# A change to a kernel

A Trainium2 kernel in raw Bass. Each change is traced through the code before it is run; then its result is given, and at the end why.

## The inputs

The reference program's inputs, by name, type and shape:

~~~text
x: float32 [16, 64, 256]
ctx_768: float32 [16, 1024, 192]
L0_xattn_Wq: float32 [256, 256]
L0_xattn_bq: float32 [256]
L0_xattn_Wk: float32 [256, 192]
L0_xattn_bk: float32 [256]
L0_xattn_Wv: float32 [256, 192]
L0_xattn_bv: float32 [256]
L0_attn_w_qkv: float32 [256, 768]
L0_attn_ln_w: float32 [256]
L0_attn_w_proj: float32 [256, 256]
L0_ffn_gate_w: float32 [8, 256]
L0_ffn_w1: float32 [8, 256, 704]
L0_ffn_w2: float32 [8, 704, 256]
L0_ffn_w3: float32 [8, 256, 704]
L0_ffn_sw1: float32 [256, 384]
L0_ffn_sw2: float32 [384, 256]
L0_ffn_sw3: float32 [256, 384]
L1_xattn_Wq: float32 [256, 256]
L1_xattn_bq: float32 [256]
L1_xattn_Wkv: float32 [512, 192]
L1_xattn_bkv: float32 [512]
L1_xattn_Wo: float32 [256, 256]
L1_xattn_bo: float32 [256]
L1_attn_attention_mask: int32 [4, 512]
L1_attn_ln_attn_g: float32 [256]
L1_attn_ln_attn_b: float32 [256]
L1_attn_Wq: float32 [256, 256]
L1_attn_bq: float32 [256]
L1_attn_Wk: float32 [256, 256]
L1_attn_bk: float32 [256]
L1_attn_Wv: float32 [256, 256]
L1_attn_bv: float32 [256]
L1_attn_ln_conv_g: float32 [256]
L1_attn_ln_conv_b: float32 [256]
L1_attn_conv_w: float32 [256, 64, 4]
L1_attn_conv_b: float32 [256]
L1_attn_ln_boom_g: float32 [256]
L1_attn_ln_boom_b: float32 [256]
L1_attn_Wb: float32 [1024, 256]
L1_attn_bb: float32 [1024]
L1_attn_Wu: float32 [256, 1024]
L1_attn_bu: float32 [256]
L1_ffn_router_W: float32 [256, 8]
L1_ffn_router_b: float32 [8]
L1_ffn_W1: float32 [8, 256, 1024]
L1_ffn_b1: float32 [8, 1024]
L1_ffn_W2: float32 [8, 1024, 256]
L1_ffn_b2: float32 [8, 256]
L2_xattn_Wq: float32 [256, 512]
L2_xattn_Wk: float32 [192, 512]
L2_xattn_Wv: float32 [192, 512]
L2_xattn_Wo: float32 [512, 256]
L2_xattn_bo: float32 [256]
L2_attn_theta_log: float32 [128]
L2_attn_nu_log: float32 [128]
L2_attn_gamma_log: float32 [128]
L2_attn_B_re: float32 [128, 256]
L2_attn_B_im: float32 [128, 256]
L2_attn_C_re: float32 [256, 128]
L2_attn_C_im: float32 [256, 128]
L2_attn_D: float32 [256]
L2_ffn_Wg: float32 [256, 8]
L2_ffn_bg: float32 [8]
L2_ffn_W1: float32 [8, 256, 1024]
L2_ffn_W2: float32 [8, 256, 1024]
L2_ffn_W3: float32 [8, 1024, 256]
L3_xattn_Wq: float32 [256, 512]
L3_xattn_Wk: float32 [192, 512]
L3_xattn_Wv: float32 [192, 512]
L3_xattn_Wo: float32 [512, 256]
L3_xattn_bo: float32 [256]
L3_attn_in_proj_w: float32 [256, 1024]
L3_attn_conv_w: float32 [512, 1, 3]
L3_attn_conv_b: float32 [512]
L3_attn_x_proj_w: float32 [512, 544]
L3_attn_dt_proj_w: float32 [512, 512]
L3_attn_dt_proj_b: float32 [512]
L3_attn_out_proj_w: float32 [512, 256]
L3_attn_A_log: float32 [512, 16]
L3_attn_D_param: float32 [512]
L3_ffn_k0: bool [512, 1024]
L3_ffn_k1: bool [1024, 1024]
L3_ffn_k2: bool [1024, 256]
L3_ffn_s0: float32 []
L3_ffn_s1: float32 []
L3_ffn_s2: float32 []
~~~

## The kernel

This version passes the check below. Parts that the changes do not touch are left out, as marked.

~~~python
import concourse.bass as bass
from concourse import mybir
from contextlib import ExitStack
F32 = mybir.dt.float32
F32R = mybir.dt.float32r
U8 = mybir.dt.uint8
I32 = mybir.dt.int32
ALU = mybir.AluOpType
ACT = mybir.ActivationFunctionType
AX = mybir.AxisListType
P = 128
B, S, D = 16, 64, 256
T = B * S
NT = T // P
DC = D // P
SK, CC = 1024, 192
C1 = CC - P
KT = SK // P
HALF = 512
HT = NT // 2
EPS = 1e-5
# ... lines 22 to 32 stand in the diff
        self.gathered = [nc.alloc_semaphore(f"rows_gathered_{n}") for n in range(len(LANDINGS))]
# ... lines 34 to 38 left out
        self.slots_gathered = [nc.alloc_semaphore(f"slots_gathered_{n}") for n in range(len(LANDINGS))]
        self.slots_gathered_early = [nc.alloc_semaphore(f"early_slots_gathered_{n}") for n in range(2)]
        self.far = nc.alloc_semaphore("weights_of_later_stages")
# ... lines 42 to 51 left out
        for to, source in loads:
# ... lines 53 to 57 left out
class Stage:
    def __init__(self, chip):
        self.chip, self.nc = chip, chip.nc
        self.mine = list(chip.sets[chip.stages % 2])
        self.other = chip.sets[(chip.stages + 1) % 2]
        self.first = chip.stages == 0
        chip.stages += 1
        self.stack = ExitStack()
# ... lines 66 to 70 left out
    def sbuf(self, *shape, dtype=F32):
        self.chip.names = n = self.chip.names + 1
        return self.stack.enter_context(self.nc.sbuf_tensor(f"buf{n}", list(shape), dtype))
    def psum(self, *shape):
        self.chip.names = n = self.chip.names + 1
        return self.stack.enter_context(self.nc.psum_tensor(f"acc{n}", list(shape), F32))
    def sems(self, n):
        return [self.mine.pop() for _ in range(n)]
# ... lines 79 to 81 left out
        return self.stack.enter_context(self.nc.Block(no_gpsimd_drain=True))
# ... lines 83 to 87 left out
class Chain:
    def __init__(self, eng, sem, base=0):
        self.eng, self.sem, self.base, self.n = eng, sem, base, 0
    def link(self, ins):
        self.n += 1
        ins.then_inc(self.sem, 1)
        self.eng.wait_ge(self.sem, self.base + self.n)
class Statistics:
    def __init__(self, chip, st, src, twice=False, ahead=False):
        self.src, self.twice, self.n, self.ahead = src, twice, chip.norm, ahead
        self.measured, self.rooted = st.sems(2)
        self.raw = st.sbuf(P, NT, 6)
    def tile(self, dve, j):
        n = self.n
        if self.ahead and j == NT - 1:
            return
        dve.bn_stats(self.raw[:, j, :], self.src[:, j, :]).then_inc(self.measured, 1)
        dve.wait_ge(self.measured, 2 * j + 1)
        dve.bn_aggr(n.mv[:, j, :], self.raw[:, j, :]).then_inc(self.measured, 1)
# ... lines 107 to 115 left out
        c.link(dve.scalar_tensor_tensor(out=n.shift[:, :], in0=n.mv[:, :, 0], scalar=-1.0, in1=n.rstd[:, :],
                                        op0=ALU.mult, op1=ALU.mult))
# ... lines 118 to 123 left out
    def root(self, act):
        n = self.n
        if self.ahead:
            act.wait_ge(self.measured, 2)
            act.activation(n.std[:, 0:1], n.mv[:, 0, 1:2], ACT.Sqrt, bias=n.eps[:, 0:1])
            return
        act.wait_ge(self.measured, 2 * NT)
        act.activation(n.std[:, :], n.mv[:, :, 1], ACT.Sqrt, bias=n.eps[:, 0:1]).then_inc(self.rooted, 1)
        if self.twice:
            act.wait_ge(self.measured, 2 * NT + 3)
            act.activation(n.std[:, :], n.var[:, :], ACT.Sqrt, bias=n.eps[:, 0:1]).then_inc(self.rooted, 1)
class Ahead:
    def __init__(self, chip, st, statistics, keep, tiles):
        self.chip, self.statistics, self.keep, self.tiles = chip, statistics, keep, tiles
        self.links = 0
        self.rooted, self.inverted, self.normed, self.turned = st.sems(4)
        chip.normed_tiles = tiles
    def normalise(self, pool, tiles):
        n, s, at = self.chip.norm, self.statistics, slice(tiles.start, tiles.stop)
        pool.wait_ge(s.measured, 2 * tiles.stop)
        c = Chain(pool, self.rooted, self.links)
        c.link(pool.tensor_scalar(n.spread[:, at], n.mv[:, at, 1], EPS, None, ALU.add))
        c.link(pool.tensor_tensor(n.rstd[:, at], n.spread[:, at], n.minus_half[:, at], ALU.pow))
        self.links += c.n
        for j in tiles:
            pool.tensor_scalar(self.keep[:, j, :], s.src[:, j, :], n.mv[:, j, 0:1], n.rstd[:, j:j + 1],
                               ALU.subtract, ALU.mult).then_inc(self.normed, 1)
    def wait_normed(self, eng):
        eng.wait_ge(self.normed, self.tiles)
    def root(self, act, j):
        n = self.chip.norm
        act.wait_ge(self.statistics.measured, 2 * j + 2)
        act.activation(n.std[:, j:j + 1], n.mv[:, j, 1:2], ACT.Sqrt, bias=n.eps[:, 0:1]).then_inc(self.rooted, 1)
# ... lines 157 to 160 left out
    def scale(self, pool):
        n, s = self.chip.norm, self.statistics
        for j in range(self.tiles):
            pool.wait_ge(self.inverted, j + 1)
            pool.tensor_scalar(self.keep[:, j, :], s.src[:, j, :], n.mv[:, j, 0:1], n.rstd[:, j:j + 1],
                               ALU.subtract, ALU.mult).then_inc(self.normed, 1)
# ... lines 167 to 172 left out
    def copy(self, act, acc, dst, gain=None):
        act.wait_ge(self.turned, 1)
        for c in range(DC):
            if gain is None:
# ... lines 177 to 182 stand in the diff
        self.spread, self.minus_half = sb(P, NT), sb(P, NT)
        self.var, self.std, self.rstd, self.shift, self.rstd2, self.shift2 = (sb(P, NT) for _ in range(6))
def idle_products(chip, pe, acc, n):
    for _ in range(n):
# ... lines 187 to 192 stand in the diff
    def wait(self, eng, h):
        if not self.first:
# ... lines 195 to 201 left out
def normed_jobs(chip, src, keep, dst, ident, jobs, loads=(), gain=None, twice=False, sets=(), setup=None, early=None,
                at=None, then=None, nbanks=4, also=None, stats=None, own=None, each_half=None, rest_at=None, ahead=None, both=False):
# ... lines 204 to 213 stand in the diff
        done = {"act": act_done, "dve": dve_done, "steps": steps, "act_steps": act_steps}
        early, then, at = early or {}, then or {}, at or {}
        statistics = Statistics(chip, st, stats, ahead=ahead is not None) if stats is not None else None
        next_norm = Ahead(chip, st, statistics, ahead, NT - 1) if ahead is not None else None
# ... lines 218 to 226 stand in the diff
                for c in range(DC):
                    ins = pe.transpose(turned[c][j // HT][:, tile(j % HT)], keep[:, j, tile(c)], ident[:, :])
# ... lines 229 to 237 left out
        for _, _, _, on, _ in jobs:
            counts[on] += 1
            turn.append(counts[on])
        if rest_at is None:
            rest_at = next((i for i, job in enumerate(jobs) if job[0]), len(jobs))
        block = st.block()
        def to(c, h):
# ... lines 245 to 253 left out
        def _(sync):
            st.clear_other_set(sync)
            chip.load_far(sync, loads)
            if also is not None:
# ... lines 258 to 266 stand in the diff
                dve.wait_ge(last_rooted, 1)
                dve.reciprocal(rstd[:, first:NT], n.std[:, first:NT]).then_inc(last_measured, 1)
                dve.wait_ge(last_measured, 3)
            for j in by_vector:
                dve.tensor_scalar(keep[:, j, :], src[:, j, :], n.mv[:, j, 0:1], rstd[:, j:j + 1],
                                  ALU.subtract, ALU.mult).then_inc(dve_normed, 1)
            for buffer, value in sets:
                dve.memset(buffer, value).then_inc(cleared, 1)
            if "dve" in early:
                early["dve"](dve)
            if first and both:
                dve.wait_ge(features_turned, HT)
                dve.tensor_copy(to(1, 1), source(1, 1)).then_inc(dve_copied, 1)
            for h in range(0 if first else 2):
                dve.wait_ge(features_turned, 4 * h + 4)
                if gain is None:
                    dve.tensor_copy(to(1, h), source(1, h)).then_inc(dve_copied, 1)
                else:
                    dve.tensor_scalar(to(1, h), source(1, h), gain[:, 0, 1:2], gain[:, 1, 1:2], ALU.mult, ALU.add
# ... lines 286 to 296 stand in the diff
                if on == "dve":
                    dve.wait_ge(filled, i + 1)
                    write(dve, banks[i % nbanks][rows(r), 0:w]).then_inc(dve_done, 1)
# ... lines 300 to 303 left out
            if statistics:
# ... lines 305 to 316 stand in the diff
                    copy_by_act(act, c, 1).then_inc(act_copied, 1)
            for h in range(0 if first else 2):
                act.wait_ge(features_turned, 4 * h + 4)
# ... lines 320 to 329 stand in the diff
                if on == "act":
                    act.wait_ge(filled, i + 1)
                    write(act, banks[i % nbanks][rows(r), 0:w]).then_inc(act_done, 1)
            if "act" in then:
                then["act"](act, done)
            if next_norm:
                next_norm.wait_normed(act)
# ... lines 337 to 372 left out
def matmul_jobs(chip, jobs, loads, setup=None, nbanks=6, then=None, stats=None, twice=False, ahead=(), also=None, first=None,
                between=None):
    nc = chip.nc
    with Stage(chip) as st:
        banks = [st.psum(P, HALF) for _ in range(nbanks)]
        loaded, prepared, filled, act_done, dve_done, steps, act_steps, pool_steps = st.sems(8)
# ... lines 379 to 381 left out
        for _, _, on, _ in jobs:
            counts[on] += 1
            turn.append(counts[on])
        statistics = Statistics(chip, st, stats, twice=twice) if stats is not None else None
# ... lines 386 to 462 left out
def halves(h):
    return slice(h * HALF, (h + 1) * HALF)
# ... lines 465 to 468 left out
    def __init__(self, chip, sb, w):
        self.chip = chip
        self.par, self.restart = sb(P, 3), sb(P, S)
        self.tmp, self.scratch = sb(P, 8), sb(P, 2, S)
        self.cos, self.sin = sb(P, S + 1), sb(P, S + 1)
        self.drive_cos, self.drive_sin, self.minus_cos, self.minus_sin = (sb(P, S) for _ in range(4))
        self.loads = [(self.par[:, n:n + 1], w["L2_attn_" + x]) for n, x in enumerate(("theta_log", "nu_log", "gamma_log"))
                      ] + [(self.restart[:, :], w["L2_attn_restart"].partition_broadcast(P))]
        self.theta, self.rate, self.gamma, self.size = (self.tmp[:, n:n + 1] for n in range(4))
        self.steps = 0
    def exponents(self, act):
        chip, par = self.chip, self.par
# ... lines 481 to 484 left out
        act.activation(self.size, self.rate, ACT.Exp, scale=-1.0).then_inc(chip.lam_ready, 1)
# ... lines 486 to 530 left out
        sb = buffers(chip, es)
# ... lines 532 to 534 left out
        back = [sb(P, T) for _ in range(4)]
# ... lines 536 to 609 left out
    views, at = [], 0
# ... lines 611 to 623 left out
    def sb(*shape, dtype=F32):
        chip.names = n = chip.names + 1
        return es.enter_context(chip.nc.sbuf_tensor(f"buf{n}", list(shape), dtype))
    return sb
def tile(j):
    return slice(j * P, (j + 1) * P)
# ... lines 630 to 632 left out
def binary_mlp(chip, X, xn, xnT, ident, w, front, ahead):
    F = 1024
# ... lines 635 to 637 left out
        sb = buffers(chip, es)
# ... lines 639 to 766 left out
def conv_pool_mlp(chip, X, xn, xnT, ident, w, front, ahead):
    K, F = 4, 1024
# ... lines 769 to 772 left out
        sb = buffers(chip, es)
# ... lines 774 to 908 left out
        normed_jobs(chip, H, xn, aT, ident, [], gain=gains[:, 1], stats=H, ahead=xn, own=pooled,
                    then={"act": lambda act, done: work["act"](act)})
        g = sb(P, FC, T)
        jobs = []
# ... lines 913 to 917 left out
        normed_jobs(chip, H, xn, aT, ident, jobs, gain=gains[:, 2], rest_at=2)
        jobs = []
# ... lines 920 to 926 left out
        matmul_jobs(chip, jobs, [], stats=X, ahead=ahead)
E = 8
def peeled(eng, n, first=1, last=0):
# ... lines 930 to 937 left out
    jobs = []
# ... lines 939 to 944 left out
    normed_jobs(chip, X, xn, xnT, ident, jobs, loads=loads, both=True, then={"dve": lambda dve, done: chip.wait_far(dve)})
class Choice:
    def __init__(self, sb, logits, K):
        self.logits, self.K = logits, K
        self.by_expert, self.all_by_expert, self.upto = sb(P, K, E, NT), sb(P, E, NT), sb(P, E, NT)
        self.picks = self.by_expert[:, :, :, :].rearrange("p k e j -> p k j e")
        self.both = self.all_by_expert[:, :, :].rearrange("p e j -> p j e")
        self.hit, self.rest, self.ex, self.place = (sb(P, NT, E) for _ in range(4))
        self.part, self.top, self.best = sb(P, K, NT, E), sb(P, NT), sb(P, NT)
# ... lines 954 to 993 left out
    def shift(self, dve):
# ... lines 995 to 998 left out
    def weigh(self, c, dve, scale, over_all):
        K = self.K
# ... lines 1001 to 1012 left out
TILES = 26
def routing_tables(sb, w, first_rows=False):
# ... lines 1015 to 1019 left out
def routed_experts(chip, X, xn, xnT, ident, logits, K, tables, width, gated, loads_of, ahead, shared=None):
    nc = chip.nc
    by_products = shared is None
    bias = not gated
# ... lines 1024 to 1027 left out
    with ExitStack() as es:
        sb = buffers(chip, es)
        choice = Choice(sb, logits, K)
        tiles, base, grid = sb(P, E), sb(P, E), sb(P, TILES * E)
        behind, lower, tile_rows, descending, ascending, restart = (tables[n] for n in (
            "behind", "lower", "tile_rows", "descending", "ascending", "restart"))
# ... lines 1034 to 1040 stand in the diff
            c.link(dve.tensor_tensor(g, count.unsqueeze(2).broadcast_to(square),
                                     tile_rows[:, 0:E].unsqueeze(1).broadcast_to(square), ALU.is_gt))
            c.link(dve.tensor_reduce(tiles[:, :], g, AX.X, ALU.add))
# ... lines 1044 to 1061 left out
        with Stage(chip) as st:
# ... lines 1063 to 1065 left out
            rows_in = [st.sbuf(P, D) for _ in range(2)]
# ... lines 1067 to 1073 stand in the diff
            acc_down = [st.psum(P, D) for _ in range(2)]
            acc_turn = st.psum(P, DC, P)
            acc_route = st.psum(P, HALF)
            acc_pos, acc_count = acc_route[:, 0:NT * E], acc_route[:, NT * E:NT * E + E]
            up_in, down_in, row_in, written = st.sems(2), st.sems(2), st.sems(2), st.sems(2)
            steps, ranked, numbered, placed, tabled, shifted, exp_done = st.sems(7)
            scattered, gathered = chip.scattered, chip.gathered
            sent, layer = chip.moved * NT * 16, chip.routed
            chip.moved += K
            chip.routed += 1
            (padded, turned, taken_ready, up_filled, silu_done, hid_ready, down_filled, given_ready,
             rest_filled, rest_done, first_added, added, earlier_written, all_written) = st.sems(14)
            n_up, n_down = (UP, 2 if last < P else 1) if gated else (UP, 2)
            if shared:
# ... lines 1088 to 1094 stand in the diff
            def rounds_of(eng):
# ... lines 1096 to 1100 left out
            def wait_past(eng, sem, value):
# ... lines 1102 to 1151 left out
            def _(pool):
                pool.wait_ge(chip.rows_cleared, 32)
                pool.wait_ge(placed, 1)
                for j in range(NT):
                    for k in range(K):
                        pool.indirect_dma_start(chip.sent_rows, bass.IndirectOffsetOnAxis(row_int[:, k, j:j + 1], axis=0),
                                                xn[:, j, :], None).then_inc(scattered, 16)
# ... lines 1159 to 1170 stand in the diff
            def _(pe):
# ... lines 1172 to 1235 left out
                for i in rounds(pe, count):
                    for x in range(2):
# ... lines 1238 to 1241 left out
                            take(1, 0, 1)
# ... lines 1243 to 1250 stand in the diff
                    act.wait_ge(turned, n + 1)
                    wait_past(act, up_filled, (n - 1) * M)
                    act.copy(taken[x][:, :, :], acc_turn[:, :, :]).then_inc(taken_ready, 1)
# ... lines 1254 to 1265 left out
                for i in rounds(act, count):
                    for x in range(2):
# ... lines 1268 to 1281 left out
                        if gated:
                            act.wait_ge(down_filled, n + 1)
                            wait_past(act, written[x], i * 16)
                            act.copy(given[x][:, :], acc_down[x][:, :]).then_inc(given_ready, 1)
                        act.wait_ge(given_ready, n + 1)
                        act.dma_start(chip.done[bass.ds(n, 1)].rearrange("o p d -> (o p) d"), given[x][:, :]
                                      ).then_inc(written[x], 16)
# ... lines 1289 to 1295 stand in the diff
# ... lines 1296 to 1322 left out
                if shared:
                    for n in range(3, 4 * MS, 2):
                        combine(n)
                    for j in range(NT):
                        dve.wait_ge(rest_filled, 4 * MS + j + 1)
                        dve.tensor_tensor(X[:, j, :], X[:, j, :], acc_up[j % RING][:, 0:D], ALU.add
                                          ).then_inc(rest_done, 1)
# ... lines 1330 to 1335 stand in the diff
                for i in rounds(dve, count):
                    for x in range(2):
# ... lines 1338 to 1344 left out
                        else:
# ... lines 1346 to 1348 left out
                            dve.tensor_tensor(given[x][:, :], acc_down[x][:, :], b_dn[x][:, :], ALU.add
                                              ).then_inc(given_ready, 1)
                if K == 2:
# ... lines 1352 to 1369 stand in the diff
# ... lines 1370 to 1375 left out
        sb = buffers(chip, es)
# ... lines 1377 to 1395 left out
        sb = buffers(chip, es)
# ... lines 1397 to 1409 left out
class FirstExperts:
    HID = 1024
    def __init__(self, chip, sb, w):
        self.chip, self.w = chip, w
        self.W1, self.W2 = ([sb(P, DC, self.HID) for _ in range(2)] for _ in range(2))
        self.W3 = [sb(P, self.HID // P, D) for _ in range(2)]
# ... lines 1416 to 1420 left out
def capacity_experts(chip, X, xn, xnT, ident, w, front, ahead):
# ... lines 1422 to 1427 left out
    K = 2
    RING = 4
    with ExitStack() as es:
        sb = buffers(chip, es)
        gate, gb = front
        logits = sb(P, NT, E)
        choice = Choice(sb, logits, K)
        spill = sb(P, NT, E)
# ... lines 1436 to 1442 stand in the diff
# ... lines 1443 to 1458 left out
        with Stage(chip) as st:
# ... lines 1460 to 1462 left out
# ... lines 1463 to 1469 stand in the diff
            acc_turn = st.psum(P, DC, HALF // 2)
            acc_back = st.psum(HC, 2, D)
            acc_pos = st.psum(P, HALF)[:, 0:NT * E]
            up_in, down_in, row_in, written, written_early = (st.sems(2) for _ in range(5))
# ... lines 1474 to 1480 stand in the diff
# ... lines 1481 to 1505 left out
            def _(pool):
                pool.wait_ge(chip.slots_cleared, 48)
                pool.wait_ge(placed, 1)
                for j in range(NT):
# ... lines 1510 to 1512 left out
                    if j % 2:
                        pool.wait_ge(scattered, 16 * K * (j + 1))
                pool.wait_ge(found, 1)
                for k in (1, 0):
                    for x in range(2):
                        if k:
                            pool.wait_ge(written_early[x], (E - x) // 2 * 16)
# ... lines 1520 to 1526 stand in the diff
            def _(pe):
# ... lines 1528 to 1558 left out
                for e in range(E):
# ... lines 1560 to 1584 left out
                    for c in range(DC):
                        for k in range(M):
                            if c == 0:
                                pe.wait_ge(hid_ready, e * M + k + 1)
                            ins = pe.matmul(acc_down[:, c, 0:CAP], W3[x][:, k, tile(c)], hid[:, k, :],
# ... lines 1590 to 1597 stand in the diff
                    act.wait_ge(turned, e + 1)
                    if e >= 2:
                        act.wait_ge(up_filled, (e - 1) * M)
                    act.copy(taken[e % 2][:, :, :], acc_turn[:, :, 0:CAP]).then_inc(taken_ready, 1)
# ... lines 1602 to 1609 left out
                for e in range(E):
                    for m in range(M):
# ... lines 1612 to 1615 left out
                        act.activation(sil[:, n % RING, :], acc_up[n % RING][:, 0, 0:CAP], ACT.Silu).then_inc(silu_done, 1)
# ... lines 1617 to 1621 left out
                    if e:
# ... lines 1623 to 1629 stand in the diff
                    dve.wait_ge(turned_back, e + 1)
                    if e >= 2:
# ... lines 1632 to 1651 stand in the diff
                choice.count_up(dve, restart[:, :]).then_inc(ranked, 1)
# ... lines 1653 to 1655 left out
                dve.tensor_copy(to_int[:, :, :], row[:, :, :]).then_inc(placed, 1)
# ... lines 1657 to 1668 left out
                dve.wait_ge(has_row_ready, 2 * NT)
# ... lines 1670 to 1675 stand in the diff
                    for m in range(M):
                        n = e * M + m
                        dve.wait_ge(silu_done, n + 1)
                        dve.tensor_tensor(hid[:, m, :], sil[:, n % RING, :], acc_up[n % RING][:, 1, 0:CAP], ALU.mult
                                          ).then_inc(hid_ready, 1)
# ... lines 1681 to 1689 stand in the diff
def one_head_xattn(chip, X, xn, xnT, ident, w, front, ahead):
    nc = chip.nc
    PAIRS, RING = NT, 4
    Wq, bq = front
    with ExitStack() as es:
        sb = buffers(chip, es)
# ... lines 1696 to 1720 left out
        jobs = []
# ... lines 1722 to 1726 left out
        normed_jobs(chip, X, xn, xnT, ident, jobs, also=load_pairs(1), loads=chip.phases.loads,
                    then={"dve": lambda dve, done: chip.wait_far(dve)})
        jobs = []
# ... lines 1730 to 1736 left out
        matmul_jobs(chip, jobs, [], first=chip.phases.exponents,
                    then={"pool": lambda pool, done: chip.phases.angle(pool)}, also=load_pairs(2))
# ... lines 1739 to 1872 left out
                def scale(p):
                    v = slice(p, p + 1)
                    dve.reciprocal(inverse[:, v], total[:, v]).then_inc(inverse_ready, 1)
                    dve.wait_ge(inverse_ready, p + 1)
                    dve.wait_ge(mixed_filled, p + 1)
                    if p:
                        dve.wait_ge(mixed_turned, p)
                    dve.tensor_scalar(mixed[:, :], acc_o, inverse[:, v], None, ALU.mult).then_inc(mixed_ready, 1)
                def add(p):
                    dve.wait_ge(y_filled, p + 1)
                    dve.tensor_tensor(X[:, p, :], X[:, p, :], acc_y[:, 0:D], ALU.add).then_inc(added, 1)
                    dve.wait_ge(added, p + 1)
                    statistics.tile(dve, p)
# ... lines 1886 to 1902 left out
        statistics = Statistics(chip, st, X)
# ... lines 1904 to 1936 left out
def attend_eight(chip, X, xn, xnT, q0, q1, Wv0, Wv1, Wo, bias, first, w, ident, ahead):
    nc = chip.nc
    HEADS = 8
    PAIRS = B * 2
# ... lines 1941 to 1960 left out
        statistics = Statistics(chip, st, X, ahead=True)
        next_norm = Ahead(chip, st, statistics, xn, NT - 1)
# ... lines 1963 to 2176 left out
            def add(g):
                if g == 0:
                    dve.wait_ge(biased, 1)
                dve.wait_ge(y_filled, g + 1)
                dve.tensor_tensor(X[:, g, :], X[:, g, :], acc_y, ALU.add).then_inc(added, 1)
                dve.wait_ge(added, g + 1)
                statistics.tile(dve, g)
# ... lines 2184 to 2199 left out
def eight_head_xattn(chip, X, xn, xnT, ident, w, Wq, ahead):
    HEADS, DH = 8, 64
    INNER = HEADS * DH
    MC = INNER // P
    with ExitStack() as es:
        sb = buffers(chip, es)
        q0, q1 = sb(P, B, HEADS, S), sb(P, B, HEADS, S)
        Wv0, Wv1, Wo, bias = sb(P, MC, P), sb(P, MC, P), sb(P, MC, D), sb(P, D)
# ... lines 2208 to 2256 left out
    HT = KT // 2
    with ExitStack() as es:
        sb = buffers(chip, es)
# ... lines 2260 to 2262 left out
        Wo, bias, bk, bv = sb(P, DC, D), sb(P, D), sb(P, DC), sb(P, DC)
        own, shift = sb(P, 2 * DH), sb(P, DC, 2)
# ... lines 2265 to 2273 left out
        jobs = []
# ... lines 2275 to 2537 left out
                def add(g):
                    if g == 0:
                        dve.wait_ge(biased, 1)
                    dve.wait_ge(y_filled, g + 1)
                    dve.tensor_tensor(X[:, g, :], X[:, g, :], acc_y, ALU.add).then_inc(added, 1)
                    dve.wait_ge(added, g + 1)
                    statistics.tile(dve, g)
# ... lines 2545 to 2570 left out
        sb = buffers(chip, es)
# ... lines 2572 to 2899 left out
        jobs = []
# ... lines 2901 to 2910 left out
        matmul_jobs(chip, jobs, [], stats=X, ahead=ahead,
                    between={1 + n: first_signs(n % DC, n // DC) for n in range(4)})
# ... lines 2913 to 2915 left out
def local_attention(chip, X, xn, xnT, ident, w, W, ahead):
    nc = chip.nc
    DH = 16
    GROUPS = NT
    with ExitStack() as es:
        sb = buffers(chip, es)
# ... lines 2922 to 2924 left out
        late = []
        with ExitStack() as inner:
# ... lines 2927 to 2963 left out
            def root(act, done):
                act.wait_ge(done["steps"], 4 * NT + 2)
                act.activation(std[:, :], ms[:, :], ACT.Sqrt).then_inc(done["act_steps"], 1)
# ... lines 2967 to 2975 left out
            for c in range(DC):
                chip.names += 1
                late.append(es.enter_context(nc.psum_tensor(f"acc{chip.names}", [P, HALF], F32)))
# ... lines 2979 to 3019 left out
        with Stage(chip) as st:
# ... lines 3021 to 3151 left out
            def _(dve):
# ... lines 3153 to 3162 left out
                def normalise(g):
                    t, n = blocks(probs[g % 3]), total[g % 2]
                    dve.wait_ge(exp_done, g + 1)
                    dve.tensor_reduce(n[:, :], t, AX.X, ALU.add).then_inc(summed, 1)
                    dve.wait_ge(summed, g + 1)
                    dve.reciprocal(n[:, :], n[:, :]).then_inc(inverted, 1)
                    dve.wait_ge(inverted, g + 1)
                    dve.tensor_tensor(t, t, n[:, :].unsqueeze(2).broadcast_to([P, 16, S]), ALU.mult).then_inc(normed, 1)
                def add(g):
                    dve.wait_ge(y_filled, g + 1)
                    dve.tensor_tensor(X[:, g, :], X[:, g, :], acc_y[:, 0:D], ALU.add).then_inc(added, 1)
                    dve.wait_ge(added, g + 1)
                    statistics.tile(dve, g)
# ... lines 3176 to 3183 left out
def program(nc, w, out, stages):
    chip = Chip(nc)
    with ExitStack() as es:
        X = es.enter_context(nc.sbuf_tensor("x_tokens", [P, NT, D], F32))
        xn = es.enter_context(nc.sbuf_tensor("xn_tokens", [P, NT, D], F32))
        xnT = es.enter_context(nc.sbuf_tensor("xn_features", [P, DC, T], F32))
        ident = es.enter_context(nc.sbuf_tensor("identity", [P, P], F32))
        zeros = chip.zeros = es.enter_context(nc.sbuf_tensor("zeros", [P, D], F32))
        chip.sent_rows = nc.dram_tensor("rows_sent", [TILES * P, D], F32, kind="Internal").ap()
        chip.done_rows = nc.dram_tensor("rows_done", [TILES * P, D], F32, kind="Internal").ap()
        slots = E * int(T / E * 1.25)
        chip.slots_sent = nc.dram_tensor("slots_sent", [slots + E * T, D], F32, kind="Internal").ap()
        chip.slots_done = nc.dram_tensor("slots_done", [slots + 1, D], F32, kind="Internal").ap()
# ... lines 3197 to 3202 stand in the diff
            own = {k[len(prefix):]: v for k, v in w.items() if k.startswith(prefix)}
            return {**own, "ctx": w["ctx"], "ctxT": w["ctxT"], "x": w["x"], "identity": w["identity"]}
        fronts = [FRONTS[s](chip, sub(s + "_")) for s in stages] + [((), [])]
        chip.first_loads = fronts[0][1]
        chip.ident = ident
        chip.out = out
# ... lines 3209 to 3356 left out
~~~

## The check

Each version is built for the chip and then run in the instruction-level simulator with its race detector on. The run must end, and the outputs must be finite and agree with the reference within bounds. A version can fail by a data race, a semaphore race, a deadlock, NaN or inf, wrong values, a read of memory that it has not written, or a refusal by the build. The simulator fills memory that was never written with NaN and refuses most reads of bytes that still belong to an earlier tile.

## Change 1, to the kernel above

~~~diff
--- before.py
+++ after.py
@@ -22,11 +22,12 @@
 LANDINGS = ((0, 1), (2, 3), (4, 5), (6,), (7,))
 LANDING = [n for n, tiles in enumerate(LANDINGS) for _ in tiles]
 class Chip:
-    SEMS = 32
+    SEMS = 36
     def __init__(self, nc):
         self.nc = nc
         self.sets = [[nc.alloc_semaphore(f"stage_{s}_{n}") for n in range(self.SEMS)] for s in range(2)]
         self.stages = self.names = self.normed_tiles = 0
+        self.late = None
         self.folded = nc.alloc_semaphore("residual_folded")
         self.rows_cleared = nc.alloc_semaphore("rows_cleared")
         self.scattered = nc.alloc_semaphore("rows_scattered")
@@ -177,6 +178,86 @@
                 act.copy(dst[:, c, halves(0)], acc(c))
             else:
                 act.activation(dst[:, c, halves(0)], acc(c), ACT.Identity, bias=gain[:, 1, c:c + 1], scale=gain[:, 0, c:c + 1])
+class FirstHalf:
+    def __init__(self, chip, st, statistics, keep, dst, banks):
+        self.chip, self.statistics, self.keep, self.dst, self.banks = chip, statistics, keep, dst, banks
+        self.scaled, self.by_act, self.by_dve, self.turned = st.sems(4)
+        chip.normed_tiles = HT
+    def scale(self, dve, x):
+        n, at = self.chip.norm, slice(2 * x, 2 * x + 2)
+        dve.wait_ge(self.statistics.rooted, x + 1)
+        c = Chain(dve, self.scaled, 2 * x)
+        c.link(dve.reciprocal(n.rstd[:, at], n.std[:, at]))
+        c.link(dve.scalar_tensor_tensor(out=n.shift[:, at], in0=n.mv[:, at, 0], scalar=-1.0, in1=n.rstd[:, at],
+                                        op0=ALU.mult, op1=ALU.mult))
+    def on_vector(self, dve, measure):
+        n, src = self.chip.norm, self.statistics.src
+        for j in range(HT - 1):
+            measure(j)
+        self.scale(dve, 0)
+        measure(HT - 1)
+        self.scale(dve, 1)
+        dve.tensor_scalar(self.keep[:, 2, :], src[:, 2, :], n.mv[:, 2, 0:1], n.rstd[:, 2:3], ALU.subtract, ALU.mult
+                          ).then_inc(self.by_dve, 1)
+        dve.wait_ge(self.turned, 1)
+        dve.tensor_copy(self.dst[:, 1, halves(0)], self.banks[1])
+    def on_scalar(self, act):
+        n, src = self.chip.norm, self.statistics.src
+        def root(x):
+            at = slice(2 * x, 2 * x + 2)
+            act.wait_ge(self.statistics.measured, 4 * x + 4)
+            act.activation(n.std[:, at], n.mv[:, at, 1], ACT.Sqrt, bias=n.eps[:, 0:1]).then_inc(self.statistics.rooted, 1)
+        def normalise(j):
+            act.activation(self.keep[:, j, :], src[:, j, :], ACT.Identity, bias=n.shift[:, j:j + 1], scale=n.rstd[:, j:j + 1]
+                           ).then_inc(self.by_act, 1)
+        root(0)
+        act.wait_ge(self.scaled, 2)
+        normalise(0)
+        normalise(1)
+        root(1)
+        act.wait_ge(self.scaled, 4)
+        normalise(3)
+        act.wait_ge(self.turned, 1)
+        act.copy(self.dst[:, 0, halves(0)], self.banks[0])
+    def on_tensor(self, pe):
+        for j, sem, value in ((0, self.by_act, 1), (1, self.by_act, 2), (2, self.by_dve, 1), (3, self.by_act, 3)):
+            pe.wait_ge(sem, value)
+            for c in range(DC):
+                ins = pe.transpose(self.banks[c][:, tile(j)], self.keep[:, j, tile(c)], self.chip.ident[:, :])
+        ins.then_inc(self.turned, 1)
+class LateRows:
+    def __init__(self, chip, landed):
+        self.chip, self.landed = chip, landed
+    def one_tile(self, dve, c, X, j):
+        chip, n = self.chip, self.chip.norm
+        dve.wait_ge(*self.landed(j))
+        c.link(dve.scalar_tensor_tensor(out=X[:, j, :], in0=chip.late_rows[:, j - HT, :], scalar=chip.late_scale[:, j - HT:j - HT + 1],
+                                        in1=X[:, j, :], op0=ALU.mult, op1=ALU.add))
+        c.link(dve.bn_stats(n.raw[:, :], X[:, j, :]))
+        c.link(dve.bn_aggr(n.mv[:, j, :], n.raw[:, :]))
+    def scale(self, dve, c, at):
+        n = self.chip.norm
+        c.link(dve.reciprocal(n.rstd[:, at], n.std[:, at]))
+        c.link(dve.scalar_tensor_tensor(out=n.shift[:, at], in0=n.mv[:, at, 0], scalar=-1.0, in1=n.rstd[:, at],
+                                        op0=ALU.mult, op1=ALU.mult))
+    def on_vector(self, dve, X, measured, rooted):
+        c = Chain(dve, measured)
+        for j in range(HT, NT - 1):
+            self.one_tile(dve, c, X, j)
+        dve.wait_ge(rooted, 1)
+        self.scale(dve, c, slice(HT, HT + 2))
+        self.one_tile(dve, c, X, NT - 1)
+        dve.wait_ge(rooted, 2)
+        self.scale(dve, c, slice(HT + 2, NT))
+    def on_scalar(self, act, measured, rooted, normalise):
+        n = self.chip.norm
+        for x, roots_at, scaled_at, tiles in ((0, 6, 11, (4, 5)), (1, 14, 16, (7,))):
+            at = slice(HT + 2 * x, HT + 2 * x + 2)
+            act.wait_ge(measured, roots_at)
+            act.activation(n.std[:, at], n.mv[:, at, 1], ACT.Sqrt, bias=n.eps[:, 0:1]).then_inc(rooted, 1)
+            act.wait_ge(measured, scaled_at)
+            for j in tiles:
+                normalise(j)
 class Norm:
     def __init__(self, sb):
         self.mv, self.eps, self.raw = sb(P, NT, 2), sb(P, 1), sb(P, 6)
@@ -187,6 +268,8 @@
         pe.matmul(acc[:, 0:D], chip.ident[:, :], chip.zeros[:, :], start=True, stop=True)
 BY_SCALAR = (1, 4, 6)
 BY_VECTOR = (0, 2, 3, 5, 7)
+LATE_BY_SCALAR = (4, 5, 7)
+LATE_BY_VECTOR = (6,)
 class Features:
     def __init__(self, first, both, dve_copied, act_copied):
         self.first, self.both, self.dve_copied, self.act_copied = first, both, dve_copied, act_copied
@@ -204,10 +287,15 @@
     nc = chip.nc
     n = chip.norm
     first, chip.normed_tiles = chip.normed_tiles, 0
+    late, chip.late = chip.late, None
     rstd, shift = (n.rstd2, n.shift2) if twice else (n.rstd, n.shift)
-    by_scalar, by_vector = ((), tuple(range(first, NT))) if first else (BY_SCALAR, BY_VECTOR)
+    by_scalar, by_vector = BY_SCALAR, BY_VECTOR
+    if late:
+        by_scalar, by_vector, both, nbanks = LATE_BY_SCALAR, LATE_BY_VECTOR, True, nbanks + DC
+    elif first:
+        by_scalar, by_vector = (), tuple(range(first, NT))
     with Stage(chip) as st:
-        turned = [[st.psum(P, HALF) for h in range(2)] for c in range(DC)]
+        turned = [[None if late and h == 0 else st.psum(P, HALF) for h in range(2)] for c in range(DC)]
         banks = [st.psum(P, HALF) for _ in range(nbanks)]
         (cleared, dve_normed, act_normed, features_turned, dve_copied, act_copied, prepared, filled, act_done, dve_done,
          steps, act_steps, last_measured, last_rooted) = st.sems(14)
@@ -218,9 +306,7 @@
         features = Features(first, both, dve_copied, act_copied)
         def turn_tiles(pe, tiles):
             for j in tiles:
-                if first and j >= first:
-                    pe.wait_ge(dve_normed, j - first + 1)
-                elif j in by_scalar:
+                if j in by_scalar:
                     pe.wait_ge(act_normed, by_scalar.index(j) + 1)
                 elif j in by_vector:
                     pe.wait_ge(dve_normed, by_vector.index(j) + 1)
@@ -258,9 +344,18 @@
                 also(sync)
             if "sync" in work:
                 work["sync"](sync)
+        def prepare(dve):
+            chain = Chain(dve, steps)
+            setup(dve, chain)
+            chain.link(dve.engine_nop())
+            dve.sem_inc(prepared, 1)
         @block.vector
         def _(dve):
-            if first:
+            if late:
+                if setup is not None:
+                    prepare(dve)
+                late.on_vector(dve, src, last_measured, last_rooted)
+            elif first:
                 dve.bn_stats(n.raw[:, :], src[:, NT - 1, :]).then_inc(last_measured, 1)
                 dve.wait_ge(last_measured, 1)
                 dve.bn_aggr(n.mv[:, NT - 1, :], n.raw[:, :]).then_inc(last_measured, 1)
@@ -286,11 +381,8 @@
                                       ).then_inc(dve_copied, 1)
                 if each_half is not None:
                     each_half(dve, h, turned, dve_copied, act_copied)
-            if setup is not None:
-                chain = Chain(dve, steps)
-                setup(dve, chain)
-                chain.link(dve.engine_nop())
-                dve.sem_inc(prepared, 1)
+            if setup is not None and not late:
+                prepare(dve)
             for i, (half, pairs, (r, w), on, write) in enumerate(jobs):
                 if i in at.get("dve", {}):
                     at["dve"][i](dve, done)
@@ -305,12 +397,17 @@
                 statistics.close(dve)
         @block.scalar
         def _(act):
-            if first:
-                act.wait_ge(last_measured, 2)
-                act.activation(n.std[:, first:NT], n.mv[:, first:NT, 1], ACT.Sqrt, bias=n.eps[:, 0:1]).then_inc(last_rooted, 1)
-            for j in by_scalar:
+            def normalise(j):
                 act.activation(keep[:, j, :], src[:, j, :], ACT.Identity, bias=shift[:, j:j + 1], scale=rstd[:, j:j + 1]
                                ).then_inc(act_normed, 1)
+            if late:
+                late.on_scalar(act, last_measured, last_rooted, normalise)
+            else:
+                if first:
+                    act.wait_ge(last_measured, 2)
+                    act.activation(n.std[:, first:NT], n.mv[:, first:NT, 1], ACT.Sqrt, bias=n.eps[:, 0:1]).then_inc(last_rooted, 1)
+                for j in by_scalar:
+                    normalise(j)
             def last_half():
                 act.wait_ge(features_turned, HT)
                 for c in range(1 if both else DC):
@@ -320,10 +417,10 @@
                 copy_by_act(act, 0, h).then_inc(act_copied, 1)
             if "act" in early:
                 early["act"](act)
-            if first and not jobs:
+            if first and not jobs or late:
                 last_half()
             for i, (half, pairs, (r, w), on, write) in enumerate(jobs):
-                if first and i == rest_at:
+                if first and not late and i == rest_at:
                     last_half()
                 if i in at.get("act", {}):
                     at["act"][i](act, done)
@@ -1034,7 +1131,7 @@
         ones, tile_expert, half = sb(P, P), sb(P, TILES), sb(1, 2)
         expert_int, rounds_int = sb(1, TILES, dtype=I32), sb(1, 2, dtype=I32)
         row, scale = sb(P, K, NT), sb(P, K, NT)
-        row_int = sb(P, K, NT, dtype=I32)
+        row_int = chip.row_int[:, 0:K, :]
         def place(c, dve, pos, count):
             g = grid[:, 0:E * E].rearrange("p (a b) -> p a b", b=E)
             square = [P, E, E]
@@ -1067,7 +1164,7 @@
             taken = [st.sbuf(P, DC, P) for _ in range(2)]
             sil, hid = st.sbuf(P, RING, P), st.sbuf(P, M, P)
             given = [st.sbuf(P, D) for _ in range(2)]
-            back = st.sbuf(P, NT, K, D)
+            back, back_early = st.sbuf(P, HT, D), st.sbuf(P, NT, D) if K == 2 else None
             if by_products:
                 has_row, has_row_ready = st.sbuf(P, NT, P), st.sem()
             acc_up = [st.psum(P, HALF) for _ in range(RING)]
@@ -1088,7 +1185,11 @@
                 s1, s3, s2, hid_s = shared
                 MS = s2.shape[1]
                 gate_s = st.sbuf(P, RING, HALF)
-            statistics = Statistics(chip, st, X)
+            statistics = Statistics(chip, st, X, ahead=True)
+            next_norm = FirstHalf(chip, st, statistics, xn, xnT, [a[:, :] for a in acc_up[0:DC]])
+            def landed(j):
+                return gathered[LANDING[j]], 16 * len(LANDINGS[LANDING[j]]) * (layer + 1)
+            chip.late = LateRows(chip, landed)
             block = st.block()
             def up(x, u, m):
                 return acc_up[(x * M + m) % RING][:, u * P:(u + 1) * P]
@@ -1159,12 +1260,13 @@
                 if K == 2:
                     pool.wait_ge(earlier_written, 2)
                     for j in range(NT):
-                        pool.indirect_dma_start(back[:, j, 1, :], None, chip.done_rows,
+                        pool.indirect_dma_start(back_early[:, j, :], None, chip.done_rows,
                                                 bass.IndirectOffsetOnAxis(row_int[:, 1, j:j + 1], axis=0)
                                                 ).then_inc(chip.gathered_early[j // 4], 16)
                 pool.wait_ge(all_written, 1)
                 for j in range(NT):
-                    pool.indirect_dma_start(back[:, j, 0, :], None, chip.done_rows,
+                    to = back[:, j, :] if j < HT else chip.late_rows[:, j - HT, :]
+                    pool.indirect_dma_start(to, None, chip.done_rows,
                                             bass.IndirectOffsetOnAxis(row_int[:, 0, j:j + 1], axis=0)
                                             ).then_inc(gathered[LANDING[j]], 16)
             @block.tensor
@@ -1243,8 +1345,9 @@
                         else:
                             take(n + 1, i + x, 1 - x)
                             down_products(n, i, x)
-                pe.wait_ge(added, NT - 2)
-                idle_products(chip, pe, acc_down[0], 6)
+                pe.wait_ge(added, 2)
+                idle_products(chip, pe, acc_down[0], 5)
+                next_norm.on_tensor(pe)
             @block.scalar
             def _(act):
                 def take_out(n, x):
@@ -1289,7 +1392,7 @@
                 for x in range(2):
                     act.wait_ge(written[x], count * 16)
                 act.sem_inc(all_written, 1)
-                statistics.root(act)
+                next_norm.on_scalar(act)
             @block.vector
             def _(dve):
                 def combine(n):
@@ -1330,6 +1433,7 @@
                     dve.wait_ge(rest_done, 2 * MS + NT)
                 dve.wait_ge(exp_done, 1)
                 choice.weigh(c, dve, scale, True)
+                c.link(dve.tensor_copy(chip.late_scale[:, :], scale[:, 0, HT:NT]))
                 dve.wait_ge(tabled, 1)
                 silu_before = 2 * MS if shared else 0
                 count = rounds_of(dve)
@@ -1352,18 +1456,16 @@
                     for j in range(NT):
                         if j % 4 == 0:
                             dve.wait_ge(chip.gathered_early[j // 4], 64)
-                        dve.scalar_tensor_tensor(out=X[:, j, :], in0=back[:, j, 1, :], scalar=scale[:, 1, j:j + 1],
+                        dve.scalar_tensor_tensor(out=X[:, j, :], in0=back_early[:, j, :], scalar=scale[:, 1, j:j + 1],
                                                  in1=X[:, j, :], op0=ALU.mult, op1=ALU.add).then_inc(first_added, 1)
                     dve.wait_ge(first_added, NT)
-                for j in range(NT):
-                    g = LANDING[j]
-                    if j == LANDINGS[g][0]:
-                        dve.wait_ge(gathered[g], 16 * len(LANDINGS[g]) * (layer + 1))
-                    dve.scalar_tensor_tensor(out=X[:, j, :], in0=back[:, j, 0, :], scalar=scale[:, 0, j:j + 1],
+                def measure(j):
+                    dve.wait_ge(*landed(j))
+                    dve.scalar_tensor_tensor(out=X[:, j, :], in0=back[:, j, :], scalar=scale[:, 0, j:j + 1],
                                              in1=X[:, j, :], op0=ALU.mult, op1=ALU.add).then_inc(added, 1)
                     dve.wait_ge(added, j + 1)
                     statistics.tile(dve, j)
-                statistics.close(dve)
+                next_norm.on_vector(dve, measure)
 SHARED = 384
 def shared_and_routed_front(chip, w):
     gate, s1, s3, s2 = front_views(chip, (DC, E), (DC, SHARED), (DC, SHARED), (SHARED // P, D))
@@ -1436,7 +1538,7 @@
         behind, ones, firsts = sb(P, P), sb(P, P), sb(P, 3 * E)
         descending, restart = sb(P, E), sb(P, E * NT)
         row, scale = sb(P, K, NT), sb(P, K, NT)
-        to_int, from_int = sb(P, K, NT, dtype=I32), sb(P, K, NT, dtype=I32)
+        to_int, from_int = sb(P, K, NT, dtype=I32), chip.row_int
         first_rows = sb(P, 2, CAP)
         gate_products(chip, X, xn, xnT, ident, gate, gb, logits,
                       [(behind[:, :], w["behind"]), (firsts[:, :], w["firsts"].partition_broadcast(P)),
@@ -1463,7 +1565,7 @@
             sil, hid = st.sbuf(P, RING, CAP), st.sbuf(P, M, CAP)
             out = st.sbuf(P, DC, CAP)
             given = [st.sbuf(HC, 2, D) for _ in range(2)]
-            back = st.sbuf(P, NT, K, D)
+            back, back_early = st.sbuf(P, HT, D), st.sbuf(P, NT, D)
             has_row, has_row_ready = [st.sbuf(P, NT, CAP) for _ in range(2)], st.sem()
             acc_up = [st.psum(P, 2, HALF // 2) for _ in range(RING)]
             acc_down = st.psum(P, DC, HALF // 2)
@@ -1474,7 +1576,11 @@
             scattered, gathered = chip.slots_scattered, chip.slots_gathered
             (turned, taken_ready, up_filled, silu_done, hid_ready, down_filled, out_ready, turned_back, given_ready,
              added, steps, ranked, numbered, placed, found, shifted, exp_done) = st.sems(17)
-            statistics = Statistics(chip, st, X)
+            statistics = Statistics(chip, st, X, ahead=True)
+            next_norm = FirstHalf(chip, st, statistics, xn, xnT, [a.rearrange("p u r -> p (u r)") for a in acc_up[0:DC]])
+            def landed(j):
+                return gathered[LANDING[j]], 16 * len(LANDINGS[LANDING[j]])
+            chip.late = LateRows(chip, landed)
             sent = chip.slots_sent[0:SLOTS].rearrange("(e s p) d -> e p s d", s=2, p=HC)
             done = chip.slots_done[0:SLOTS].rearrange("(e s p) d -> e p s d", s=2, p=HC)
             early = chip.slots_early[0:SLOTS - CAP].rearrange("(e s p) d -> e p s d", s=2, p=HC)
@@ -1520,7 +1626,8 @@
                         else:
                             pool.wait_ge(written[x], E // 2 * 16)
                     for j in range(NT):
-                        pool.indirect_dma_start(back[:, j, k, :], None, (chip.slots_done, chip.slots_early)[k],
+                        to = back_early[:, j, :] if k else back[:, j, :] if j < HT else chip.late_rows[:, j - HT, :]
+                        pool.indirect_dma_start(to, None, (chip.slots_done, chip.slots_early)[k],
                                                 bass.IndirectOffsetOnAxis(from_int[:, k, j:j + 1], axis=0)
                                                 ).then_inc(chip.slots_gathered_early[j // 4] if k else gathered[LANDING[j]], 16)
             @block.tensor
@@ -1590,8 +1697,9 @@
                                             start=(k == 0), stop=(k == M - 1))
                     ins.then_inc(down_filled, 1)
                 give(E - 1)
-                pe.wait_ge(added, 2 * NT - 4)
-                idle_products(chip, pe, acc_up[0][:, 0, :], 7)
+                pe.wait_ge(added, NT + 2)
+                idle_products(chip, pe, acc_up[DC][:, 0, :], 5)
+                next_norm.on_tensor(pe)
             @block.scalar
             def _(act):
                 def take_out(e):
@@ -1623,7 +1731,7 @@
                         act.wait_ge(turned_back, e)
                     act.copy(out[:, :, :], acc_down[:, :, 0:CAP]).then_inc(out_ready, 1)
                 put_out(E - 1)
-                statistics.root(act)
+                next_norm.on_scalar(act)
             @block.vector
             def _(dve):
                 def give_out(e):
@@ -1632,20 +1740,19 @@
                         dve.wait_ge(written[e % 2], e // 2 * 16)
                         dve.wait_ge(written_early[e % 2], e // 2 * 16)
                     dve.tensor_copy(given[e % 2][:, :, :], acc_back[:, :, :]).then_inc(given_ready, 1)
-                def add(k):
+                def add_early():
                     for j in range(NT):
-                        g = LANDING[j]
-                        if k and j % 4 == 0:
+                        if j % 4 == 0:
                             dve.wait_ge(chip.slots_gathered_early[j // 4], 64)
-                        if k == 0 and j == LANDINGS[g][0]:
-                            dve.wait_ge(gathered[g], 16 * len(LANDINGS[g]))
-                        if k == 0:
-                            dve.wait_ge(added, j + 1)
-                        dve.scalar_tensor_tensor(out=X[:, j, :], in0=back[:, j, k, :], scalar=scale[:, k, j:j + 1],
+                        dve.scalar_tensor_tensor(out=X[:, j, :], in0=back_early[:, j, :], scalar=scale[:, 1, j:j + 1],
                                                  in1=X[:, j, :], op0=ALU.mult, op1=ALU.add).then_inc(added, 1)
-                        if k == 0:
-                            dve.wait_ge(added, NT + j + 1)
-                            statistics.tile(dve, j)
+                def measure(j):
+                    dve.wait_ge(*landed(j))
+                    dve.wait_ge(added, NT + j)
+                    dve.scalar_tensor_tensor(out=X[:, j, :], in0=back[:, j, :], scalar=scale[:, 0, j:j + 1],
+                                             in1=X[:, j, :], op0=ALU.mult, op1=ALU.add).then_inc(added, 1)
+                    dve.wait_ge(added, NT + j + 1)
+                    statistics.tile(dve, j)
                 c = Chain(dve, steps)
                 c.link(dve.memset(ones[:, :], 1.0))
                 choice.choose(c, dve, descending[:, :])
@@ -1670,6 +1777,7 @@
                 find(c, dve).then_inc(found, 1)
                 dve.wait_ge(exp_done, 1)
                 choice.weigh(c, dve, scale, False)
+                c.link(dve.tensor_copy(chip.late_scale[:, :], scale[:, 0, HT:NT]))
                 for e in range(E):
                     if e:
                         dve.wait_ge(down_filled, e)
@@ -1681,9 +1789,8 @@
                         if e and m == 2:
                             give_out(e - 1)
                 give_out(E - 1)
-                for k in (1, 0):
-                    add(k)
-                statistics.close(dve)
+                add_early()
+                next_norm.on_vector(dve, measure)
 def one_head_xattn_front(chip, w):
     Wq, bq = front_views(chip, (DC, D), (DC,))
     return (Wq, bq), [(Wq[:, :, :], w["Wq"]), (bq, w["bq"])]
@@ -3197,6 +3304,9 @@
         chip.slots_early = nc.dram_tensor("slots_early", [slots - slots // E + 1, D], F32, kind="Internal").ap()
         chip.sent, chip.done = (r.rearrange("(n p) d -> n p d", p=P) for r in (chip.sent_rows, chip.done_rows))
         chip.norm = Norm(buffers(chip, es))
+        chip.late_rows = es.enter_context(nc.sbuf_tensor("late_rows", [P, HT, D], F32))
+        chip.row_int = es.enter_context(nc.sbuf_tensor("row_int", [P, 2, NT], I32))
+        chip.late_scale = es.enter_context(nc.sbuf_tensor("late_scale", [P, HT], F32))
         chip.phases = Phases(chip, buffers(chip, es), w)
         chip.front = es.enter_context(nc.sbuf_tensor("first_weights", [P, FRONT], F32))
         def sub(prefix):
~~~

### Trace

1. Hunks in order.
- `Chip`: `SEMS` 32 to 36, new `late`.
- New classes `FirstHalf` (4 stage semaphores; writes half of `keep`, half of `dst`, two PSUM banks) and `LateRows` (adds, measures and scales tiles 4 to 7 in the next stage).
- Constants `LATE_BY_SCALAR` and `LATE_BY_VECTOR`.
- `normed_jobs`: takes `chip.late`, forces `both`, `nbanks + DC`, drops `turned[c][0]`, one wait rule in `turn_tiles`, `prepare` moved first when late, `last_half` moved before the jobs.
- Routed experts: `row_int` shared, `back` split, `chip.late_rows` for tiles 4 to 7, `late_scale`, new tail on PE, Act and DVE.
- Capacity experts: the same, with `add` split into `add_early` and `measure`.
- `program`: three persistent SBUF buffers.

2. Semaphores. Routed stage: 8 (four pairs) + 7 + 14 + `has_row_ready` 1 + `Statistics` 2 = 32, the old limit exactly; `st.sems(4)` gives 36, the new limit. Capacity: 10 + 1 + 17 + 2 + 4 = 34. `normed_jobs` takes 14 plus helpers that do not grow. The two sets hold 72 semaphores against the 256 on the core, of which some are reserved, with only a modest number of chip-level ones.

3. PSUM of a late stage. `turned` now holds two banks (h = 1 only) and `banks` holds 4 + 2 = 6, total 8, equal to the old 4 + 4. Any other `nbanks` also keeps its sum. Does anything touch `turned[c][0]`, now None? The DVE and Act half loops are `range(0 if first else 2)`, and `first` is HT = 4, so neither runs; `turn_tiles` indexes `j // HT`, which is 1 for tiles 4 to 7. The call sites on PE are left out, but with `first` = 7 they already had to leave half 0 alone.

4. `FirstHalf` timing. DVE measures 0, 1, 2: `measured` reaches 6. Act `root(0)` needs 4, raises `rooted` to 1. DVE `scale(0)` waits 1 and links `scaled` 1, 2. Act waits `scaled` 2, normalises 0 and 1. DVE measures 3: `measured` 8. Act `root(1)` needs 8, `rooted` 2. DVE `scale(1)` has base 2, links 3, 4. Act waits 4, normalises 3; DVE does 2. PE waits `by_act` 1, 2, `by_dve` 1, `by_act` 3. No wait precedes its producer in a cycle. The mean read in `scale` lies behind `rooted`, which lies behind the `bn_aggr` increments, so the same-engine read is covered.

5. Statistics with `ahead=True`. `tile` returns only for j = 7 and is called for 0 to 3, so counts 2j + 1 and 2j + 2 hold. `close` and its waits are gone; the new scale steps replace it.

6. PSUM reuse at the tail. Routed PE waits `added` 2, which follows the gathers, which follow `all_written`, which follows every `written`. All earlier reads of `acc_up` and `acc_down` lie before that. Transposes go to `acc_up[0]` and `acc_up[1]`, idle products to `acc_down[0]`. Capacity: idle to `acc_up[2][:, 0, :]`, 256 columns = D, transposes to banks 0 and 1. Four tiles of 128 columns fill one 512-column bank; each is a complete transpose, so cleared written bits do no harm. `turned` rides the last transpose; the Trainium skill's TensorE page says matmuls complete in program order, so one increment covers all eight.

7. Is `a.rearrange("p u r -> p (u r)")` on a PSUM handle legal? Most of this code slices before `rearrange`; the language allows it on a tensor, and (u r) is contiguous: 2 × 256. This remains a small build risk.

8. Overwriting `xn` and `xnT` in the expert stage. The pool scatter reads `xn[:, j, :]`; its completion feeds the row loads, products, writes and gathers before `added`. Shared products reading `xnT` are on PE before the transposes, and both copies wait `turned`. These writes are ordered.

9. Gathers across the stage boundary. Tiles 4 to 7 go to persistent `chip.late_rows` with persistent `row_int`, and increment chip-level `gathered[2]`, `[3]`, `[4]`. `landed(4)` and `landed(5)` wait 32·(layer+1), `landed(6)` and `landed(7)` 16·(layer+1): full counts for every transfer sharing the semaphore. `back` with HT tiles is consumed by `measure`, `back_early` by the early adds, before the stage frees them. The scale values are copied to `late_scale` under `c.link`, so the temporary may be freed.

10. Capacity counts. `add_early` gives `added` 8. `measure(0)` waits 8, increments to 9, waits 9; `measure(3)` ends at 12. PE waits NT + 2 = 10, reachable. Late tiles got their early addend before `added` 8.

11. `LateRows` counts. Three links a tile: tiles 4, 5, 6 give 3, 6, 9; after `rooted` 1 the scale gives 11; tile 7 gives 14; after `rooted` 2 the scale gives 16. Act uses 6, 11, 14, 16: roots 4:6 at 6, normalises 4, 5 at 11; roots 6:8 at 14, normalises 7 at 16. DVE then normalises 6. PE waits: `by_scalar.index` yields 1, 2, 3 for 4, 5, 7 and `by_vector.index(6)` yields 1. For `first` = 7 the rule gives `by_vector` (7,), wait 1, as before, and 4 to 6 need none.

12. `last_half` before the jobs. Act waits `features_turned` 4 before draining a job, and DVE does the same under `both`. If PE ran more than six half-0 jobs before `rest_at`, it would need a drained bank and stop for ever. Six banks are available, and a projection onto 256 or 512 features makes 2 or 4 jobs a half. The order of layers and the job lists after the expert layers are left out, so no overflow is shown.

13. `prepare` moved ahead of the `sets` memsets and `early["dve"]`. A setup that relied on a cleared buffer would break. No printed late call passes both; the setup bodies of the attention layers are left out. `done` chains on `steps` keep their count unless an early hook uses it.

14. `chip.late` must be consumed by a `normed_jobs` on X directly after. If an expert layer were last, X would lack its late rows; the order is unseen, though these stages previously fed `Statistics` for a following norm. With gain or `twice` the late path would differ; no printed evidence puts these after experts.

15. Space. K = 2: 16 KiB of `back` becomes 4 + 8 KiB, plus 4 KiB of `late_rows`: equal. K = 1: 8 becomes 4 + 4. Other stages carry about 4 KiB more; their totals cannot be formed.

16. Weighing. Every printed count closes. The riskiest new access is the gather into `chip.late_rows` outliving its stage, closed by `dve.wait_ge(*self.landed(j))` before the add. Remaining doubt lies in a bank deadlock at step 12, the setup order at step 13 and space in a full stage. The forecast is a pass.

Verdict before the run: it passes the check (chance of passing: 71 in 100).

### Result

The version passed the check. It also gave the right result on a Trainium2 chip.

## Why change 1 passed

A near version failed with a data race:

~~~text
RaceCondition: Single-core race (core 0)
WRITE(buf204) without proper synchronization with prior op READ(buf171) that updates rows_gathered_2 to 16, but this WRITE only waited on rows_gathered_2 >= 0. The current op is SDMA packets on HWDGE queue of SP (qSPDynamicHW) engines 0,1,2,3,4,5,6,7,8,9,10,11,12,13,14,15 (#197 on engine 0).
Prior Instruction I-2854 :  PL DMACopy out=[dt.float32@late_rows_set:[[1024, 128], [1, 256]]] in=[dt.float32@rows_done_set:[[256, 3328], [1, 256]], dt.int32@buf171_set+4:[[16, 128], [1, 1]], R[Pool_last_index_2852]] queue=qPoolDynamic mode=Copy oob_is_err=True cce_op=AluOpType.bypass single_packet=False ant_dge_precooked=False  update:S[rows_gathered_2]+=16
[cut]
~~~

From that version to this one:

~~~diff
--- before.py
+++ after.py
@@ -1132,5 +1132,5 @@
         expert_int, rounds_int = sb(1, TILES, dtype=I32), sb(1, 2, dtype=I32)
         row, scale = sb(P, K, NT), sb(P, K, NT)
-        row_int = sb(P, K, NT, dtype=I32)
+        row_int = chip.row_int[:, 0:K, :]
         def place(c, dve, pos, count):
             g = grid[:, 0:E * E].rearrange("p (a b) -> p a b", b=E)
@@ -1539,5 +1539,5 @@
         descending, restart = sb(P, E), sb(P, E * NT)
         row, scale = sb(P, K, NT), sb(P, K, NT)
-        to_int, from_int = sb(P, K, NT, dtype=I32), sb(P, K, NT, dtype=I32)
+        to_int, from_int = sb(P, K, NT, dtype=I32), chip.row_int
         first_rows = sb(P, 2, CAP)
         gate_products(chip, X, xn, xnT, ident, gate, gb, logits,
@@ -3306,4 +3306,5 @@
         chip.norm = Norm(buffers(chip, es))
         chip.late_rows = es.enter_context(nc.sbuf_tensor("late_rows", [P, HT, D], F32))
+        chip.row_int = es.enter_context(nc.sbuf_tensor("row_int", [P, 2, NT], I32))
         chip.late_scale = es.enter_context(nc.sbuf_tensor("late_scale", [P, HT], F32))
         chip.phases = Phases(chip, buffers(chip, es), w)
~~~

The easiest place to break is the gather of tiles 4 to 7. It is issued in the expert stage, but its wait, `dve.wait_ge(*self.landed(j))`, now runs in the next `normed_jobs`. Everything the gather touches must therefore outlive the layer's `ExitStack`, unless what reuses its bytes first waits for the gather: the destination, the DRAM source and the index operand `row_int[:, 0, j:j + 1]`. The destination and source are allocated in `program`, and `row_int = chip.row_int[:, 0:K, :]` gives the indices the same life.

The near version kept `row_int = sb(P, K, NT, dtype=I32)`. Its message shows a Pool gather into `late_rows` reading its indices from buf171 at +4. It is one of the two that update `rows_gathered_2`, the semaphore of landing (4, 5), and so likely the gather of tile 4. An SP DMA then wrote buf204, having waited only on `rows_gathered_2 >= 0`. buf204 was likely a later buffer laid over the freed indices.

The rule rests on the message and the DMA page: for work outside its own ring, a DMA's reads are not settled by its issue, and here it is the gather's completion semaphore that would settle them. In the version before change 1, DVE waited for every landing inside the stage, in the loop closed by `statistics.close(dve)`, so the local index buffer was safe. `from_int = chip.row_int` closes the same hazard in the capacity layer; a run of that layer with local indices is not shown.

The trace in hindsight. Step 9 decided it: it set the gathers that cross the stage boundary against "persistent `row_int`". It did not ask what happens if the index buffer dies while a gather still reads it. Step 16 names the gather into `chip.late_rows` and closes it with `landed(j)`. That wait orders the DVE read of the rows, but not a later DMA's reuse of the index bytes, which only the allocation in `program` prevents.

The sums of 36 and 34 semaphores, 8 banks, 16 KiB, and link counts 6, 11, 14, 16 all recount.

Steps 3, 8, 12, 13, 14 and 15 leaned on left-out lines. The pass settles their doubts for the tested build: bank deadlock, setup order, space, the consumer of `chip.late`, and step 7's `rearrange`.

To carry over. When a change moves the wait for an indirect DMA past the end of a stage or layer, check the lifetime of every operand it reads, the index buffer included, and not only of its destination.
